# A change to a kernel

A Trainium2 kernel in raw Bass. Each change is traced through the code before it is run; then its result is given, and at the end why.

## The kernel

This version passes the check below. Parts that the changes do not touch are left out, as marked.

~~~python
from contextlib import ExitStack
import numpy as np
import concourse.bass as bass
from concourse import mybir
ALU = mybir.AluOpType
ACT = mybir.ActivationFunctionType
AX_X = mybir.AxisListType.X
F32 = mybir.dt.float32
F16 = mybir.dt.float16
BF16 = mybir.dt.bfloat16
I32 = mybir.dt.int32
U32 = mybir.dt.uint32
P = 128
def moe_gnn_program(nc, x, src, dst, edge_weight, gW1, gb1, gW2, gb2, geps, goffset, gscale,
                    Wr, br, ln_g, ln_b, W1, b1, W2, b2, sum_d):
    N, D = x.shape
    E = src.shape[0]
    NE, _, H = W1.shape
    KC, HC = D // P, H // P
    NT = (N + P - 1) // P
    LAST = N - (NT - 1) * P
    NB = NT
    EC = (E + P - 1) // P
    EFULL = E // P
    EREST = E - EFULL * P
    CH = (80, 104, 104, EC - 288)
    NCH = len(CH)
    HB = 8
    T0 = [sum(CH[:c]) for c in range(NCH)]
    SN = [-(-(C + NB - 1) // HB) * HB for C in CH]
    SB = [sum(SN[:c]) for c in range(NCH)]
    STEPS = sum(SN)
    CMAX = max(CH) + max(CH) % 2
    assert max(SN) <= P and all(t % HB == 0 for t in T0)
    RG = 20
    RING = 32
    LEAD = 2 * HB
    SWB = 3
    LAG = 5
    SR = 2 * HB
    PACK = 4
    KOFF = (NT // 2 + 1) * P
    BIG = float(1 << 20)
    SHIFT = 14
    LOW = 11
    XSCALE = 1024.0
    KTOP = 2
    LN_EPS, GNN_EPS = 1e-5, 1e-10
    RC = KTOP * NT
    FT = (N * KTOP + NE * (P - 1)) // P
    XR = 4
    FT += -FT % XR
    WSCALE = 32.0
    WE = 2 * KC * H
    assert WE == 2 * HC * D
    PREP2 = 3
    LATE = (4, 5, 6, 7, 3)
    G = 5
    assert NT % G == 0
    xl_d = nc.dram_tensor("xl_d", (N, 2 * D), F16, kind="Internal").ap()
    xn_d = nc.dram_tensor("xn_d", (N + P, D), F32, kind="Internal").ap()
    biasrow_d = nc.dram_tensor("biasrow_d", (3, (NE + 1) * D), BF16, kind="Internal").ap()
    with ExitStack() as ctx:
        def sb(name, shape, dt):
            return ctx.enter_context(nc.sbuf_tensor(name, shape, dt))
        def sem(name):
            return ctx.enter_context(nc.semaphore(name))
        bank = [ctx.enter_context(nc.psum_tensor(f"bank{i}", [P, 512], F32)) for i in range(8)]
        Wall = sb("Wall", [P, 2 * NE * WE], F16)
        RA = sb("RA", [P, (NT + 1) * D], F32)
        RB = sb("RB", [P, NT * D], F32)
# ... lines 72 to 74 left out
        def f32view(t, at, n):
            return t[:, 2 * at:2 * (at + n)].bitcast(F32)
        def w2_part(e, a, part):
            pieces = Wall[:, W2BASE + e * WE + a * 2 * H:W2BASE + e * WE + (a + 1) * 2 * H]
            return pieces.rearrange("p (c two d) -> p c two d", two=2, d=D)[:, :, part, :]
        w2f = W2BASE // 2
        x_in = f32view(Wall, w2f, NT * D).rearrange("p (t d) -> p t d", d=D)
# ... lines 82 to 114 left out
        PAY = 4
# ... lines 116 to 143 left out
        after = f32view(Wall, at, P).bitcast(F16)[0:NB, :]
# ... lines 145 to 169 left out
        SWF = SWB * HB * P
        TABF = STEPS + STEPS // PACK
        REPF = P
        XEARLY = (NT * D - SWF - TABF - REPF) // D
# ... lines 174 to 189 left out
        def w2_staged(a, load=0):
            return stages[load % 2][:, a * H:(a + 1) * H].rearrange("p (c d) -> p c d", d=D)
        aggT, h1T, xT = ([rec_all[:, (2 * k + q) * D:(2 * k + q + 1) * D] for q in range(2)] for k in range(3))
        ident = sb("ident", [P, P], F32)
# ... lines 194 to 211 left out
        BC = (NE + 1) * D // P
# ... lines 213 to 239 left out
        def rslice(k, n):
            return rt[:, 200 * k:200 * k + n]
        lg = rslice(0, NT * NE).rearrange("p (t e) -> p t e", e=NE)
        eq = rslice(1, NT * NE).rearrange("p (t e) -> p t e", e=NE)
# ... lines 244 to 257 left out
        SCH = RC // 5
# ... lines 259 to 270 left out
        place_mm = sem("place_mm")
        place_taken = sem("place_taken")
        eps_in = sem("eps_in")
        w_peak = sem("w_peak")
        w_rows = sem("w_rows")
        w_tops = sem("w_tops")
        scale_ready = sem("scale_ready")
        scale_mm = sem("scale_mm")
        hi_rows = sem("hi_rows")
        xl_rows = sem("xl_rows")
        sw_hi = sem("sw_hi")
        idx_out = sem("idx_out")
        idx_turned = sem("idx_turned")
        idx_back = sem("idx_back")
        idx_mm = sem("idx_mm")
        x1_cleared = sem("x1_cleared")
        x_early = sem("x_early")
        x_late = sem("x_late")
        stats_done = sem("stats_done")
        var_ready = sem("var_ready")
        root_done = sem("root_done")
        x1_done = sem("x1_done")
        hhi_done = sem("hhi_done")
        g_scaled = sem("g_scaled")
        small_in = sem("small_in")
        const_done = sem("const_done")
        dve_step = sem("dve_step")
        act_step = sem("act_step")
        pool_step = sem("pool_step")
        xl_done = sem("xl_done")
        eps_ready = sem("eps_ready")
        acc_set = sem("acc_set")
        xl_stored = sem("xl_stored")
        spare_zeroed = sem("spare_zeroed")
        counts_ready = sem("counts_ready")
        counts_mm = sem("counts_mm")
        ends_mm = sem("ends_mm")
        room_ready = sem("room_ready")
        past_ready = sem("past_ready")
        table_mm = sem("table_mm")
        bias_mm = sem("bias_mm")
        payload_set = sem("payload_set")
        steps_built = sem("steps_built")
        lanes_built = sem("lanes_built")
        words_built = sem("words_built")
        sort_mm = sem("sort_mm")
        recs_taken = sem("recs_taken")
        gathered = [sem(f"gathered{j}") for j in range(RING)]
        sw_built = sem("sw_built")
        agg_mm = sem("agg_mm")
        agg_added = sem("agg_added")
        staged = [sem(f"staged{k}") for k in range(2)]
        w_hi = sem("w_hi")
        w_done = sem("w_done")
        b1_mm = sem("b1_mm")
        mlp_in = sem("mlp_in")
        t_mm = sem("t_mm")
        t_out = sem("t_out")
        h1_mm = sem("h1_mm")
        h1_out = sem("h1_out")
        h2_mm = sem("h2_mm")
        h2_relu = sem("h2_relu")
        x_shift = sem("x_shift")
        centred = sem("centred")
        xn_coef = sem("xn_coef")
        norm_out = sem("norm_out")
        r_mm = sem("r_mm")
        r_out = sem("r_out")
        lg_mm = sem("lg_mm")
        top_ready = sem("top_ready")
        exp_done = sem("exp_done")
        pos_ready = sem("pos_ready")
        rows_stored = sem("rows_stored")
        slot_lo_built = sem("slot_lo_built")
        slot_hi_built = sem("slot_hi_built")
        slot_gate_built = sem("slot_gate_built")
        slots_mm = sem("slots_mm")
        slots_ready = sem("slots_ready")
        b2_in = sem("b2_in")
        b2_ready = sem("b2_ready")
        xs_in = [sem(f"xs_in{q}") for q in range(XR)]
        ft_mm = sem("ft_mm")
        fx_hi = sem("fx_hi")
        fx_split = sem("fx_split")
        up_mm = sem("up_mm")
        gelu_done = sem("gelu_done")
        h_split = sem("h_split")
        down_mm = sem("down_mm")
        y_half = sem("y_half")
        y_out = sem("y_out")
        y_free = sem("y_free")
        y_added = [sem(f"y_added{q}") for q in range(2)]
        block = ctx.enter_context(nc.Block())
        FULL = (NT - 1) * P
        STORES = 16 * 2 * (NT // G + 1)
        def groups(c):
            return (CH[c] + RG - 1) // RG
        def group_cols(c, k):
            return range(k * RG, min((k + 1) * RG, CH[c]))
        def sort_tick(c, k):
            return 1 + k * (CH[c] - 22) // CH[c + 1]
        def records_tick(c):
            return sort_tick(c, CH[c + 1] - 1) + 3
        def rank_ticks(c):
            n, whole = groups(c), CH[c - 2] if c > 1 else CH[0] - HB + 5
            gap = 3 if whole > 60 else 2
            m = gap * n
            names = ("total", "start", "base", "ends", "codes", "row", "spread", "place", "table", "take")
            ticks = (2, 4, 6, 9, 12, 15, 16, 18, 20, 23) if whole > 60 else (2, 3, 4, 5, 6, 7, 8, 9, 10, 11)
            at = dict(gap=gap, **{name: m + tick for name, tick in zip(names, ticks)})
            every = (whole - 6 - at["take"]) // n
            at.update(every=every, words=at["take"] + every * (n - 1) + 2)
            assert at["words"] <= whole - 3 and at["take"] - at["place"] <= 2 * every
            return at
        def part_of(i, first, every, n):
            k, off = divmod(i - first, every)
            return k if off == 0 and 0 <= k < n else None
        CONV = [(e, k, a) for e in range(NE) for k in range(2 if e < PREP2 else 1) for a in range(2)]
        CONV_LOAD = {}
        for e, k, a in CONV:
            CONV_LOAD.setdefault((e, k), len(CONV_LOAD))
        CONV_AT = {6 + (SN[-1] - 12) // 11 * (j // 2) + 5 * (j % 2): j for j in range(len(CONV))}
        assert max(CONV_AT) < SN[-1]
        def LATE_LOAD(g):
            return 2 * ((len(CONV_LOAD) + 1) // 2 + g)
        LATE_AT = {2 + 4 * j: j for j in range(2 * (len(LATE) - 1))}
        @block.sync
        def _(sp):
            sp.wait_ge(const_done, 1)
            for a, t in ((src, e_key), (dst, e_idx), (edge_weight, ew)):
                sp.dma_start(t[:, 0:EFULL], a[0:EFULL * P].rearrange("(p c) -> p c", c=EFULL)).then_inc(edges_in, 16)
            for a, t in ((src, e_key), (dst, e_idx), (edge_weight, ew)):
                sp.dma_start(t[0:EREST, EFULL:EC], a[EFULL * P:E].rearrange("(p c) -> p c", c=1)).then_inc(edges_in, 16)
            sp.wait_ge(const_done, 2)
            for g in range(NT // G):
                full = G - 1 if g == NT // G - 1 else G
                at = g * G * P
                sp.dma_start(x_in[:, G * g:G * g + full, :], x[at:at + full * P, :].rearrange("(t p) d -> p t d", p=P)
                             ).then_inc(x_group[g], 16)
            sp.dma_start(x_in[0:LAST, NT - 1, :], x[FULL:N, :]).then_inc(x_group[NT // G - 1], 16)
            sp.wait_ge(const_done, 3)
            sp.dma_start(eps1[:, :], geps.partition_broadcast(P)).then_inc(eps_in, 16)
            sp.dma_start(rows_in[0:64, :], b1.rearrange("e (c p) -> (e c) p", p=P)).then_inc(small_in, 16)
            sp.dma_start(rows_in[64:80, :], ln_g.rearrange("e (c p) -> (e c) p", p=P)).then_inc(small_in, 16)
            sp.dma_start(rows_in[80:96, :], ln_b.rearrange("e (c p) -> (e c) p", p=P)).then_inc(small_in, 16)
            sp.dma_start(rows_in[96:98, :], gb1.rearrange("(c p) -> c p", p=P)).then_inc(small_in, 16)
            sp.dma_start(Wr_sb[:, :, :], Wr.rearrange("(c p) e -> p c e", p=P)).then_inc(small_in, 16)
            sp.dma_start(br_bc[:, :], br.partition_broadcast(P)).then_inc(small_in, 16)
            sp.dma_start(b2raw[:, 0:BC - KC], b2.rearrange("e d -> (e d)").rearrange("(p c) -> p c", p=P)).then_inc(b2_in, 16)
            sp.dma_start(b2raw[:, BC - KC:BC], gb2.rearrange("(p c) -> p c", p=P)).then_inc(b2_in, 16)
            for g in range(NT // G):
                sp.wait_ge(xl_done, G * (g + 1))
                full = G - 1 if g == NT // G - 1 else G
                at = g * G * P
                sp.dma_start(xl_d[at:at + full * P, :].rearrange("(t p) d -> p t d", p=P), x_parts[:, G * g:G * g + full, :]
                             ).then_inc(xl_stored, 16)
            sp.dma_start(xl_d[FULL:N, :], x_parts[0:LAST, NT - 1, :]).then_inc(xl_stored, 16)
            zrow = zero_h[:, :].bitcast(F32)
            for rows in (xn_d, sum_d):
                for h in range(KC):
                    sp.dma_start(rows[N:N + P, h * P:(h + 1) * P], zrow).then_inc(spare_zeroed, 16)
            sp.wait_ge(xl_stored, 16 * (NT // G + 1))
            sp.wait_ge(acc_set, NT // G)
            sp.dma_start(gw1, gW1.rearrange("(c p) n -> p c n", p=P)).then_inc(mlp_in, 16)
            sp.dma_start(gw2, gW2.rearrange("(c p) n -> p c n", p=P)).then_inc(mlp_in, 16)
            sp.dma_start(gsc_bc, gscale.partition_broadcast(P)).then_inc(mlp_in, 16)
            sp.dma_start(gof_bc, goffset.partition_broadcast(P)).then_inc(mlp_in, 16)
            sp.dma_start(x1[:, 0:XEARLY, :], x[0:XEARLY * P, :].rearrange("(t p) d -> p t d", p=P)).then_inc(x_early, 16)
            sp.wait_ge(b2_ready, 1)
            sp.dma_start(biasrow_d[:, 0:NE * D].rearrange("k (p c) -> p k c", p=P), b2parts[:, :, 0:BC - KC]).then_inc(b2_in, 16)
            sp.dma_start(biasrow_d[:, NE * D:].rearrange("k (p c) -> p k c", p=P), b2parts[:, :, BC - KC:BC]).then_inc(b2_in, 16)
            sp.wait_ge(b2_in, 64)
            sp.dma_start(gb2_rows, biasrow_d[:, NE * D:]).then_inc(mlp_in, 16)
            sp.wait_ge(payload_set, 1)
            sp.wait_ge(bias_mm, 2)
            def load_w1(e, n):
                sp.dma_start(stages[n % 2].rearrange("p (c h) -> p c h", c=KC),
                             W1[e, :, :].rearrange("(c p) h -> p c h", p=P)).then_inc(staged[n % 2], 16)
            def load_w2(e, n):
                sp.dma_start(stages[n % 2].rearrange("p (c d) -> p c d", c=HC),
                             W2[e, :, :].rearrange("(c p) d -> p c d", p=P)).then_inc(staged[n % 2], 16)
            for (e, k), n in CONV_LOAD.items():
                if n == 1:
                    sp.wait_ge(recs_taken, NCH)
                if n >= 2:
                    sp.wait_ge(w_done, 2 * (n - 1))
                if k == 0:
                    load_w1(e, n)
                else:
                    load_w2(e, n)
            sp.wait_ge(x1_cleared, 1)
# ... lines 462 to 481 left out
        def _(pool):
            steps = [0]
            def link(ins):
                steps[0] += 1
                ins.then_inc(pool_step, 1)
                pool.wait_ge(pool_step, steps[0])
# ... lines 488 to 540 left out
            for c in range(NCH):
                pool.wait_ge(recs_taken, c + 1)
                for t in range(T0[c], T0[c] + CH[c]):
                    if t >= RING:
                        of = max(k for k in range(NCH) if T0[k] <= t - RING)
                        k = t - RING - T0[of]
                        pool.wait_ge(agg_mm, SB[of] + (SN[of] if k == CH[of] - 1 else k + NB))
                    pool.indirect_dma_start(
                        out=ring[:, t % RING * 2 * D:(t % RING + 1) * 2 * D], out_offset=None, in_=xl_d,
# ... lines 550 to 570 left out
            def node_rows(t):
                return bass.IndirectOffsetOnAxis(ap=slot_tok[:, t:t + 1].bitcast(U32), axis=0)
            def gather(t):
                pool.indirect_dma_start(out=xs[t % XR], out_offset=None, in_=xn_d, in_offset=node_rows(t)
                                        ).then_inc(xs_in[t % XR], 16)
            for t in range(XR):
                gather(t)
            for t in range(FT):
                if t + XR < FT:
                    pool.wait_ge(ft_mm, 2 + t + 1)
                    gather(t + XR)
                pool.wait_ge(y_out, 2 + t + 1)
                if t:
                    pool.wait_ge(y_added[(t - 1) % 2], 16 * ((t - 1) // 2 + 1))
                    pool.sem_inc(y_free, 1)
                pool.indirect_dma_start(out=sum_d, out_offset=node_rows(t), in_=ysb[t % 2], in_offset=None,
                                        compute_op=ALU.add).then_inc(y_added[t % 2], 16)
        @block.tensor
        def _(pe):
            mm = nc.tensor.matmul
            pe.nop().then_inc(ft_mm, 2)
            pe.nop().then_inc(up_mm, 4)
            pe.nop().then_inc(down_mm, 2)
            pe.wait_ge(const_done, 3)
            misc = bank[7]
            ranks = bank[6]
            one_h32 = one_h[0:32, :]
            def column_counts(c, k):
                pe.wait_ge(oh_built, sum(groups(j) for j in range(c)) + k + 1)
                for t in group_cols(c, k):
                    m = mm(ranks[0:NB, t:t + 1], e_oh[c % 2][:, :, t], one_h[:, 0:1], start=True, stop=True)
                m.then_inc(col_counts, 1)
            def starts_of_blocks(c):
                pe.wait_ge(totals_ready, c + 1)
                mm(ranks[0:NB, 160:161], above[0:NB, 0:NB], incl[:, CH[c] - 1:CH[c]], start=True, stop=True).then_inc(block_starts, 1)
            def ends_of_pairs(c):
                pe.wait_ge(pairs_ready, c + 1)
                mm(ranks[0:NB, 164:165], upto[0:NB, 0:NB], pairs_n, start=True, stop=True).then_inc(pair_ends, 1)
            def row_of_codes(c):
                pe.wait_ge(codes_ready, c + 1)
                mm(ranks[0:1, 192:192 + SN[c]], down_h, sel[:, 0:SN[c]], start=True, stop=True)
                mm(ranks[0:1, 320:320 + SN[c]], delta_h, sel[:, 0:SN[c]], start=True, stop=True)
                mm(ranks[0:SN[c], 450:451], sel[:, 0:SN[c]], delta_h, start=True, stop=True).then_inc(code_row, 1)
            def places(c, k):
                n = sum(groups(j) for j in range(c)) + k
                cols = group_cols(c, k)
                w = len(cols) * NB
                pe.wait_ge(spread_built, n + 1)
                if n >= 2:
                    pe.wait_ge(place_taken, n - 1)
                o = bank[4 + n % 2][:, 0:w].rearrange("p (b t) -> p b t", b=NB)
                mm(o, above_big[:, :], e_oh[c % 2][:, :, cols[0]:cols[-1] + 1], start=True, stop=False)
                mm(o, unit_h, spread_d[n % 3][:, :, 0:len(cols)], start=False, stop=True).then_inc(place_mm, 1)
            def rank_part(c, i):
                at = rank_ticks(c)
                k = part_of(i, 2, at["gap"], groups(c))
                if k is not None:
                    column_counts(c, k)
                if i == at["start"]:
                    starts_of_blocks(c)
                if i == at["ends"]:
                    ends_of_pairs(c)
                if i == at["row"]:
                    row_of_codes(c)
                k = part_of(i, at["place"], at["every"], groups(c))
                if k is not None:
                    places(c, k)
            def sort_step(c, k):
                n, s = T0[c] + k, (T0[c] + k) % SR
                if n % HB == 0:
                    pe.wait_ge(lanes_built, n // HB + 1)
                pe.wait_ge(words_built, n + 1)
                if c and k == 0:
                    pe.wait_ge(idx_out, c)
                mm(bank[0][:, 0:PAY * SN[c]], lo_hot[:, n // HB % 2, n % HB // 2, :, n % 2],
                   hi_word[:, s, 0:2 * SN[c]].bitcast(F16), start=k == 0, stop=k == CH[c] - 1).then_inc(sort_mm, 1)
            def turn_indices(c):
                pe.wait_ge(idx_out, c + 1)
                nc.tensor.transpose(misc[0:SN[c], 0:P], idx_s[:, 0:SN[c]], ident[:, :]).then_inc(idx_turned, 1)
            def indices_by_tile(c):
                pe.wait_ge(idx_back, c + 1)
                mm(misc[:, P:P + CH[c]], idx_t[0:SN[c], :], tile_hot[c % 2][0:SN[c], 0:CH[c]], start=True, stop=True).then_inc(idx_mm, 1)
            words = {}
            def ring_slot(c, i):
                h, k = divmod(SB[c] + i, PACK)
                if k == 0:
                    if i == 0:
                        pe.wait_ge(steps_ready, c + 1)
                    words[h] = nc.s_assert_within(pe.value_load(slot_tab[0:1, h:h + 1]), min_val=0, max_val=RING ** PACK - 1,
                                                  skip_runtime_bounds_check_because="a word holds PACK slots of the ring")
                return (words[h] // RING ** k) % RING * (2 * D)
            def agg_step(c, i):
                n = SB[c] + i
                at = pe.snap(ring_slot(c, i))
                pe.wait_ge(sw_built, n + 1)
                if n >= 3:
                    pe.wait_ge(agg_added, n - 2)
                if i < CH[c]:
                    t = T0[c] + i
                    pe.wait_ge(gathered[t % RING], 16 * (t // RING + 1))
                o = bank[1 + n % 3][:, 0:D]
                high, low = (Sw[:, n // HB % SWB, k, n % HB // 2, :, n % 2] for k in range(2))
                mm(o, high, ring[:, bass.ds(at, D)], start=True, stop=False)
                mm(o, low, ring[:, bass.ds(at, D)], start=False, stop=False)
                mm(o, high, ring[:, bass.ds(at + D, D)], start=False, stop=True).then_inc(agg_mm, 1)
            def ln_b_product(j):
                e, k, a = CONV[j]
                load = CONV_LOAD[e, k]
                pe.wait_ge(staged[load % 2], 16 * (load // 2 + 1))
                if j:
                    pe.wait_ge(w_done, j)
                for hc in range(HC // 2):
                    for kc in range(KC):
                        w = kc * H + (HC // 2 * a + hc) * P
                        m = mm(misc[:, hc:hc + 1], stages[load % 2][:, w:w + P],
                               biasT[:, 80 + KC * e + kc:81 + KC * e + kc], start=kc == 0, stop=kc == KC - 1)
                m.then_inc(b1_mm, 1)
            for k in range(groups(0)):
                column_counts(0, k)
            starts_of_blocks(0)
            pe.wait_ge(w_peak, 1)
            mm(misc[0:1, 0:P], w_max[:, 0:1], ident[:, :], start=True, stop=True).then_inc(w_rows, 1)
            ends_of_pairs(0)
            pe.wait_ge(w_tops, 1)
            mm(misc[:, 200:201], ones[0:1, :], w_top, start=True, stop=True).then_inc(scale_mm, 1)
            row_of_codes(0)
            pe.wait_ge(const_done, 4)
            for k in range(groups(0)):
                places(0, k)
            pe.wait_ge(small_in, 96)
            pe.wait_ge(scale_ready, 1)
            nc.tensor.transpose(misc[:, 0:P], rows_in, ident[:, :]).then_inc(bias_mm, 1)
            for i in range(CH[0]):
                sort_step(0, i)
                if i >= HB:
                    rank_part(1, i - HB)
            pe.wait_ge(bias_mm, 2)
            turn_indices(0)
            indices_by_tile(0)
            for c in range(NCH):
                k = 0
                for i in range(SN[c]):
                    agg_step(c, i)
                    if c + 1 < NCH:
                        while k < CH[c + 1] and sort_tick(c, min(k + LAG, CH[c + 1] - 1)) < i:
                            sort_step(c + 1, k)
                            k += 1
                        if i == records_tick(c) + 1:
                            turn_indices(c + 1)
                        if i == records_tick(c) + 3:
                            indices_by_tile(c + 1)
                    if c + 2 < NCH:
                        rank_part(c + 2, i)
                    if c + 1 == NCH and i + 1 in CONV_AT and CONV[CONV_AT[i + 1]][1] == 0:
                        ln_b_product(CONV_AT[i + 1])
            pe.wait_ge(agg_added, STEPS)
            pe.wait_ge(mlp_in, 80)
            for n in range(-2, NT + 2 * G + 3):
                t = n + 2
                if 0 <= t < NT:
                    if t >= 2:
                        pe.wait_ge(t_out, t - 1)
                    for kc in range(KC):
                        m = nc.tensor.transpose(bank[t % 2][:, kc * P:kc * P + P], acc[:, t, kc * P:kc * P + P], ident[:, :])
                    m.then_inc(t_mm, 1)
                t = n - 2 * G - 2
                if 0 <= t < NT:
                    pe.wait_ge(norm_out, t + 1)
                    if t >= 2:
                        pe.wait_ge(r_out, t - 1)
                    for kc in range(KC):
                        m = nc.tensor.transpose(bank[5 + t % 2][:, kc * P:kc * P + P], xn[:, t, kc * P:kc * P + P], ident[:, :])
                    m.then_inc(r_mm, 1)
                t = n + 1
                if 0 <= t < NT:
                    pe.wait_ge(t_out, t + 1)
                    if t >= 2:
                        pe.wait_ge(h1_out, KC * (t - 1))
                    for oc in range(KC):
                        for kc in range(KC):
                            m = mm(bank[2 + t % 2][:, oc * P:oc * P + P], gw1[:, kc, oc * P:oc * P + P],
                                   aggT[t % 2][:, kc * P:kc * P + P], start=kc == 0, stop=kc == KC - 1)
                    m.then_inc(h1_mm, 1)
                t = n
                if 0 <= t < NT:
                    pe.wait_ge(h1_out, KC * (t + 1))
                    if t >= 1:
                        pe.wait_ge(h2_relu, t)
                    mm(bank[4][:, 0:D], one_b[:, :], gb2_rows, start=True, stop=False)
                    for kc in range(KC):
                        m = mm(bank[4][:, 0:D], h1T[t % 2][:, kc * P:kc * P + P], gw2[:, kc, :],
                               start=False, stop=kc == KC - 1)
                    m.then_inc(h2_mm, 1)
                t = n - 2 * G - 3
                if 0 <= t < NT:
                    pe.wait_ge(r_out, t + 1)
# ... lines 767 to 787 left out
            def turn(t, q, n):
                pe.wait_ge(xs_in[q], 16 * n)
                pe.wait_ge(fx_split, t + 1)
                for kc in range(KC):
                    m = nc.tensor.transpose(bank[6 + q % 2][:, kc * P:kc * P + P], xs[q][:, kc * P:kc * P + P], ident[:, :])
                m.then_inc(ft_mm, 1)
            def experts(group):
                word = pe.value_load(exp_tab[0:1, bass.ds(group, 1)], min_val=0, max_val=NE ** (XR + 1) - 1)
                return [(word // NE ** k) % NE for k in range(XR + 1)]
            def up(t, q, ex):
                e = pe.snap(ex * WE)
# ... lines 799 to 847 left out
        def _(act):
            act.nop().then_inc(gelu_done, 4)
            def root(nth, lo, hi):
                act.wait_ge(var_ready, nth)
                act.activation(rstd[:, lo:hi], lnt[:, 2, lo:hi], ACT.Sqrt).then_inc(root_done, 1)
            def rows_high(lo, hi):
                for t in range(lo, hi):
                    act.wait_ge(xl_rows, t + 1)
                    act.activation(x_parts[:, t, 0:D], x_in[:, t, :], ACT.Copy).then_inc(hi_rows, 1)
# ... lines 857 to 863 left out
            def words(n):
                act.wait_ge(steps_built, n // HB + 1)
                S = SN[max(c for c in range(NCH) if T0[c] <= n)]
                for k in range(2):
                    last = act.activation(hi_word[:, n % SR, k * S:(k + 1) * S], hi_hot[:, n // HB % 2, n % HB // 2, 0:S, n % 2],
                                          ACT.Copy, scale=pay[k][:, n:n + 1])
                last.then_inc(words_built, 1)
            def sw_low(n):
                act.wait_ge(sw_hi, n // HB + 1)
                high, low = (Sw[:, n // HB % SWB, k, n % HB // 2, :, n % 2] for k in range(2))
                act.activation(low, high, ACT.Copy,
                               scale=rec_r[:, n:n + 1]).then_inc(sw_built, 1)
# ... lines 876 to 885 left out
            for c in range(NCH - 1):
                k = 0
                for i in range(SN[c]):
                    while k < CH[c + 1] and sort_tick(c, k) <= i:
                        words(T0[c + 1] + k)
                        k += 1
                    if SB[c] + i + LEAD < STEPS:
                        sw_low(SB[c] + i + LEAD)
            def w1_high(e, a, load):
                act.wait_ge(staged[load % 2], 16 * (load // 2 + 1))
                if e == NE - 1:
                    assert load % 2 == 0
                    act.wait_ge(w_done, 2 * load)
                act.activation(Wall[:, e * WE + a * H:e * WE + (a + 1) * H], stages[load % 2][:, a * H:(a + 1) * H], ACT.Copy,
                               scale=biasT[:, 64 + KC * e + a:65 + KC * e + a]).then_inc(w_hi, 1)
            def w2_high(e, a, load):
                act.wait_ge(staged[load % 2], 16 * (load // 2 + 1))
                act.activation(w2_part(e, a, 0), w2_staged(a, load), ACT.Copy, scale=WSCALE).then_inc(w_hi, 1)
# ... lines 904 to 914 left out
            def late(j):
                w2_high(LATE[j // 2], j % 2, LATE_LOAD(j // 2))
            act.wait_ge(agg_added, STEPS)
            for n in range(-2, NT + 2 * G + 3):
                t = n + 2
# ... lines 920 to 938 left out
                t = n
                if t > 0 and t % G == 0 and t <= NT + G:
                    g = t // G - 1
                    root(3 + g, G * max(g - 1, 0), min(G * (g + 1), NT))
# ... lines 943 to 962 left out
            def x_high(t, q):
                act.wait_ge(ft_mm, 2 + t + 1)
                act.wait_ge(up_mm, 2 * t + 2)
                act.activation(xhi[q], bank[6 + q][:, 0:D], ACT.Copy).then_inc(fx_hi, 1)
            def expert_word(group):
                return act.value_load(exp_tab[0:1, bass.ds(group, 1)], min_val=0, max_val=NE ** (XR + 1) - 1)
            def gelu(t, q, word, k):
                e = act.snap((word // NE ** k) % NE * HC)
                act.wait_ge(h_split, t + 1)
                for hb in range(2):
                    act.wait_ge(up_mm, 4 + 2 * t + hb + 1)
                    for hc in range(HC // 2 * hb, HC // 2 * (hb + 1)):
                        m = act.activation(h32[q][:, hc * P:hc * P + P], bank[2 * q + hb][:, (hc % 4) * P:(hc % 4) * P + P],
                                           ACT.Gelu, bias=b1T[:, bass.ds(e + hc, 1)], scale=1.0 / WSCALE)
                    m.then_inc(gelu_done, 1)
# ... lines 978 to 991 left out
        def _(dve):
            steps = [0]
            def link(ins):
                steps[0] += 1
                ins.then_inc(dve_step, 1)
                dve.wait_ge(dve_step, steps[0])
# ... lines 998 to 1006 left out
            def column_hots(c, k):
                cols = group_cols(c, k)
                n, c0 = len(cols), T0[c] + k * RG
                number = blk_rep[:, :, 0:n] if c else iota_h[:, 0:NB].rearrange("p (b a) -> p b a", a=1).to_broadcast([P, NB, n])
                dve.tensor_tensor(e_oh[c % 2][:, :, cols[0]:cols[-1] + 1], number,
                                  blk_h[:, c0:c0 + n].rearrange("p (a t) -> p a t", a=1).to_broadcast([P, NB, n]),
                                  ALU.is_equal).then_inc(oh_built, 1)
            def totals(c):
                C = CH[c]
                dve.wait_ge(col_counts, sum(groups(j) for j in range(c + 1)))
                link(dve.tensor_tensor_scan(incl[:, 0:C], ones[0:NB, 0:C], ranks[0:NB, 0:C], 0.0, ALU.mult, ALU.add))
                dve.nop().then_inc(totals_ready, 1)
            def bases(c):
                C = CH[c]
# ... lines 1021 to 1034 left out
            def codes(c):
                C, S = CH[c], SN[c]
# ... lines 1037 to 1051 left out
            def step_table(c):
                C, S = CH[c], SN[c]
# ... lines 1054 to 1070 left out
            def spread(c, k):
                cols = group_cols(c, k)
                n, w = sum(groups(j) for j in range(c)) + k, len(cols)
                if n >= 3:
                    dve.wait_ge(place_mm, n - 2)
                own = own_rep[:, :, 0:w] if c else own_h.rearrange("p (b a) -> p b a", a=1).to_broadcast([N2, NB, w])
                dve.tensor_tensor(spread_d[n % 3][:, :, 0:w], own,
                                  base_h[:, cols[0]:cols[-1] + 1].rearrange("p (a t) -> p a t", a=1).to_broadcast([N2, NB, w]),
                                  ALU.mult).then_inc(spread_built, 1)
            def take_places(c, k):
                cols = group_cols(c, k)
                n, w = sum(groups(j) for j in range(c)) + k, len(cols)
                dve.wait_ge(place_mm, n + 1)
                dve.tensor_reduce(pos_f[:, cols[0]:cols[-1] + 1], bank[4 + n % 2][:, 0:w * NB].rearrange("p (b t) -> p t b", b=NB),
                                  AX_X, ALU.max).then_inc(place_taken, 1)
            def lanes(c):
                C, c0 = CH[c], T0[c]
                dve.wait_ge(place_taken, sum(groups(j) for j in range(c + 1)))
                link(dve.tensor_scalar(pos_i[:, 0:C], pos_f[:, 0:C], -BIG, None, ALU.add))
                link(dve.tensor_scalar(pos_j[:, 0:C], pos_i[:, 0:C], P - 1, None, ALU.bitwise_and))
                link(dve.tensor_scalar(lane_h[:, c0:c0 + C], pos_j[:, 0:C], float(P), None, ALU.add))
                link(dve.tensor_scalar(pos_j[:, 0:C], pos_i[:, 0:C], 7, P - 1, ALU.arith_shift_right, ALU.bitwise_and))
                link(dve.tensor_scalar(pos_i[:, 0:C], pos_i[:, 0:C], SHIFT, None, ALU.arith_shift_right))
                link(dve.scalar_tensor_tensor(out=step_h[:, c0:c0 + C], in0=pos_j[:, 0:C], scalar=float(P), in1=pos_i[:, 0:C],
                                              op0=ALU.add, op1=ALU.add))
# ... lines 1096 to 1116 left out
            def moments(lo, hi):
                m0, v0, m1, v1 = (stats[:, lo:hi, k] for k in (1, 2, 4, 5))
                mean, dev, var = (lnt[:, k, lo:hi] for k in range(3))
                link(dve.tensor_tensor(mean, m0, m1, ALU.add))
                link(dve.tensor_tensor(dev, m0, m1, ALU.subtract))
                link(dve.tensor_tensor(var, v0, v1, ALU.add))
                link(dve.scalar_tensor_tensor(out=dev, in0=dev, scalar=0.25, in1=dev, op0=ALU.mult, op1=ALU.mult))
                link(dve.scalar_tensor_tensor(out=var, in0=var, scalar=1.0 / D, in1=dev, op0=ALU.mult, op1=ALU.add))
            def refine(r_, v_, tmp):
                link(dve.reciprocal(r_, r_))
                link(dve.tensor_tensor(tmp, r_, r_, ALU.mult))
                link(dve.scalar_tensor_tensor(out=tmp, in0=tmp, scalar=-0.5, in1=v_, op0=ALU.mult, op1=ALU.mult))
                link(dve.scalar_tensor_tensor(out=r_, in0=tmp, scalar=1.5, in1=r_, op0=ALU.add, op1=ALU.mult))
            def coefficients(nth, lo, hi):
                dve.wait_ge(root_done, nth)
                refine(rstd[:, lo:hi], lnt[:, 2, lo:hi], lnt[:, 1, lo:hi])
                link(dve.scalar_tensor_tensor(out=nmr[:, lo:hi], in0=lnt[:, 0, lo:hi], scalar=-0.5, in1=rstd[:, lo:hi],
                                              op0=ALU.mult, op1=ALU.mult))
            for k in range(groups(0)):
                column_hots(0, k)
            def node_and_index(at):
                link(dve.tensor_scalar(blk_i[:, at], e_key[:, at], P - 1, None, ALU.bitwise_and))
                dve.tensor_scalar(pay_h[0][:, at, 1], blk_i[:, at], float(P), None, ALU.add)
                link(dve.tensor_scalar(off_zero[:, at], e_idx[:, at], float(KOFF), float(P), ALU.is_ge, ALU.mult))
                dve.scalar_tensor_tensor(out=pay_h[1][:, at, 1], in0=e_idx[:, at], scalar=-float(KOFF), in1=off_zero[:, at],
                                         op0=ALU.add, op1=ALU.add)
            def weight_halves(at):
                link(dve.tensor_scalar(w_s[:, at], ew[:, at], w_scale[:, 0:1], None, ALU.mult))
                link(dve.tensor_copy(pay_h[0][:, at, 0], w_s[:, at]))
                link(dve.tensor_tensor(pay_h[1][:, at, 0], w_s[:, at], pay_h[0][:, at, 0], ALU.subtract))
# ... lines 1147 to 1172 left out
            def row_moments(h, lo, hi):
                for t in range(lo, hi):
                    if t % G == 0:
                        dve.wait_ge(x_group[t // G], 32 if t // G == NT // G - 1 else 16)
                    dve.bn_stats(stats[:, t, :], x_in[:, t, :]).then_inc(stats_done, 1)
                dve.wait_ge(stats_done, hi)
                moments(lo, hi)
                link(dve.tensor_scalar(lnt[:, 2, lo:hi], lnt[:, 2, lo:hi], LN_EPS, None, ALU.add))
                dve.nop().then_inc(var_ready, 1)
            row_moments(0, 0, 2 * G)
            step_table(0)
            for k in range(groups(0)):
                if k >= 3:
                    spread(0, k)
                take_places(0, k)
            lanes(0)
            def normalised(nth, lo, hi):
                coefficients(nth, lo, hi)
                link(dve.tensor_scalar(rstd[:, lo:hi], rstd[:, lo:hi], XSCALE, None, ALU.mult))
                link(dve.tensor_scalar(nmr[:, lo:hi], nmr[:, lo:hi], XSCALE, None, ALU.mult))
                for t in range(lo, hi):
                    dve.tensor_scalar(x_in[:, t, :], x_in[:, t, :], rstd[:, t:t + 1], nmr[:, t:t + 1], ALU.mult, ALU.add
                                      ).then_inc(xl_rows, 1)
            def sort_batch(j, w):
                n, s = j * HB, j % 2
                c = max(k for k in range(NCH) if T0[k] <= n)
                h = (w + 1) // 2
                number = lambda rows: rep[:, 0:rows, :].rearrange("p (a n) c -> p a n c", a=1).to_broadcast([P, h, rows, 2])
                along = lambda a, rows: (a[:, n:n + 2 * h].rearrange("p (h a c) -> p h a c", a=1, c=2)
                                         .to_broadcast([P, h, rows, 2]))
                if j >= 2:
                    dve.wait_ge(sort_mm, n - HB)
                dve.tensor_tensor(hi_hot[:, s, 0:h, 0:SN[c], :], number(SN[c]), along(step_h, SN[c]), ALU.is_equal
                                  ).then_inc(steps_built, 1)
                dve.tensor_tensor(lo_hot[:, s, 0:h, :, :], number(P), along(lane_h, P), ALU.is_equal).then_inc(lanes_built, 1)
            def records(c):
                S, at = SN[c], slice(SB[c], SB[c] + SN[c])
                dve.wait_ge(sort_mm, T0[c] + CH[c])
                sorted_halves = bank[0][:, 0:PAY * S].rearrange("p (k n two) -> p k n two", k=2, two=2)
                node, high, index, low = (sorted_halves[:, k, :, 1 - h] for k in range(2) for h in range(2))
                if c:
                    dve.wait_ge(idx_turned, c)
                dve.tensor_copy(idx_s[:, 0:S], index)
                dve.tensor_copy(rec_w[:, at], high)
                dve.tensor_copy(rec_key[:, at], node)
                link(dve.tensor_copy(step_f[:, 0:S], low))
                dve.nop().then_inc(idx_out, 1)
                link(dve.scalar_tensor_tensor(out=rec_r[:, at], in0=rec_w[:, at], scalar=0.0, in1=rec_w[:, at],
                                              op0=ALU.is_equal, op1=ALU.add))
                link(dve.reciprocal(rec_r[:, at], rec_r[:, at]))
                link(dve.tensor_tensor(rec_r[:, at], rec_r[:, at], step_f[:, 0:S], ALU.mult))
            def indices_back(c):
                dve.wait_ge(idx_turned, c + 1)
                dve.wait_ge(steps_ready, c + 1)
                link(dve.tensor_copy(idx_t[0:SN[c], :], bank[7][0:SN[c], 0:P]))
                dve.nop().then_inc(idx_back, 1)
            def indices(c):
                C, c0 = CH[c], T0[c]
                dve.wait_ge(idx_mm, c + 1)
                link(dve.tensor_scalar(step_f[:, 0:C], bank[7][:, P:P + C], 0.0, -float(P), ALU.is_gt, ALU.mult))
                link(dve.scalar_tensor_tensor(out=rec_i[:, c0:c0 + C], in0=bank[7][:, P:P + C], scalar=float(KOFF), in1=step_f[:, 0:C],
                                              op0=ALU.add, op1=ALU.add))
                dve.nop().then_inc(recs_taken, 1)
            normalised(1, 0, 2 * G)
            dve.wait_ge(const_done, 5)
            for n in range(CH[0]):
                if n == HB:
                    row_moments(1, 2 * G, NT)
                    node_and_index(rest)
                    normalised(2, 2 * G, NT)
                    weight_halves(rest)
                    dve.nop().then_inc(payload_set, 1)
                    dve.wait_ge(const_done, 6)
                if n >= HB:
                    rank_part(1, n - HB)
                if n % HB == 0:
                    sort_batch(n // HB, HB)
            dve.wait_ge(xl_rows, NT)
            dve.wait_ge(eps_ready, 1)
            for g in range(NT // G):
                rows = slice(G * g, G * (g + 1))
                dve.tensor_scalar(acc[:, rows, :], x_in[:, rows, :], eps1[:, 0:1], None, ALU.mult).then_inc(acc_set, 1)
            records(0)
            indices_back(0)
            indices(0)
            def sw_batch(j):
                n, s = j * HB, j % SWB
                number = rep.rearrange("p (a n) c -> p a n c", a=1).to_broadcast([P, HB // 2, P, 2])
                along = lambda a: (a[:, n:n + HB].rearrange("p (h a c) -> p h a c", a=1, c=2)
                                   .to_broadcast([P, HB // 2, P, 2]))
                if j >= SWB:
                    dve.wait_ge(agg_mm, (j - SWB + 1) * HB)
                high = Sw[:, s, 0, :, :, :]
                link(dve.tensor_tensor(high, number, along(rec_key), ALU.is_equal))
                dve.tensor_tensor(high, high, along(rec_w), ALU.mult).then_inc(sw_hi, 1)
            def rows_of(n):
                return nc.s_assert_within(dve.value_load(blk_tab[0:1, n:n + 1]), min_val=0, max_val=NB * D,
                                          skip_runtime_bounds_check_because="a step's block is one of NB or the one after them")
            def agg_add(n, at):
                dve.wait_ge(agg_mm, n + 1)
                if n:
                    dve.wait_ge(agg_added, n)
                a = RA[:, bass.ds(at, D)]
                dve.tensor_tensor(a, a, bank[1 + n % 3][:, 0:D], ALU.add).then_inc(agg_added, 1)
            def w1_low(j):
                e, k, a = CONV[j]
                dve.wait_ge(w_hi, j + 1)
                dve.scalar_tensor_tensor(out=Wall[:, e * WE + (KC + a) * H:e * WE + (KC + a + 1) * H],
                                         in0=stages[CONV_LOAD[e, k] % 2][:, a * H:(a + 1) * H], scalar=biasT[:, 64 + KC * e + a:65 + KC * e + a],
                                         in1=Wall[:, e * WE + a * H:e * WE + (a + 1) * H],
                                         op0=ALU.mult, op1=ALU.subtract)
                dve.wait_ge(b1_mm, 2 * e + a + 1)
                at = e * HC + a * (HC // 2)
                dve.tensor_tensor(b1T[:, at:at + HC // 2], biasT[:, at:at + HC // 2],
                                  bank[7][:, 0:HC // 2], ALU.add).then_inc(w_done, 1)
            def w2_low(e, a, n, load):
                dve.wait_ge(w_hi, n + 1)
                dve.scalar_tensor_tensor(out=w2_part(e, a, 1), in0=w2_staged(a, load), scalar=WSCALE, in1=w2_part(e, a, 0),
                                         op0=ALU.mult, op1=ALU.subtract).then_inc(w_done, 1)
            def late(j):
                w2_low(LATE[j // 2], j % 2, len(CONV) + j, 0)
            dve.wait_ge(acc_set, NT // G)
            link(dve.memset(RA[:, NT * D:], 0.0))
            for j in range(LEAD // HB):
                sw_batch(j)
            for c in range(NCH):
                k = 0
                for i in range(SN[c]):
                    if c + 2 < NCH:
                        rank_part(c + 2, i)
                    if c + 1 < NCH:
                        while k < CH[c + 1] and sort_tick(c, k) - 1 <= i:
                            sort_batch((T0[c + 1] + k) // HB, min(HB, CH[c + 1] - k))
                            k += HB
                        if i == records_tick(c):
                            records(c + 1)
                        if i == records_tick(c) + 2:
                            indices_back(c + 1)
                        if i == records_tick(c) + 4:
                            indices(c + 1)
                    at = rows_of(SB[c] + i)
                    if (SB[c] + i) % HB == 0 and SB[c] + i + LEAD < STEPS:
                        sw_batch((SB[c] + i + LEAD) // HB)
                    agg_add(SB[c] + i, at)
                    if c + 1 == NCH and i in CONV_AT:
                        e, k2, a = CONV[CONV_AT[i]]
                        if k2 == 0:
                            w1_low(CONV_AT[i])
                        else:
                            w2_low(e, a, CONV_AT[i], CONV_LOAD[e, k2])
                if c == 0:
                    dve.wait_ge(b2_in, 32)
                    link(dve.tensor_scalar(b2raw[:, 0:BC - KC], b2raw[:, 0:BC - KC], WSCALE, None, ALU.mult))
                    for part in range(3):
                        link(dve.tensor_copy(b2parts[:, part, :], b2raw[:, :]))
                        if part < 2:
                            link(dve.tensor_tensor(b2raw[:, :], b2raw[:, :], b2parts[:, part, :], ALU.subtract))
                    dve.nop().then_inc(b2_ready, 1)
                    dve.wait_ge(bias_mm, 2)
                    link(dve.tensor_scalar(biasT[:, 64:80], biasT[:, 64:80], WSCALE, None, ALU.mult))
                    dve.nop().then_inc(g_scaled, 1)
            dve.wait_ge(agg_mm, STEPS)
            link(dve.memset(x1[:, NT - 1, :], 0.0))
            dve.nop().then_inc(x1_cleared, 1)
            dve.wait_ge(mlp_in, 80)
            nstat = NT
            def row_stats(rows, t):
                dve.bn_stats(stats[:, t, :], rows[:, t, :]).then_inc(stats_done, 1)
            for n in range(NT + G + 1):
                u = n - G
                if n > 0 and n % G == 0:
                    g = n // G - 1
                    coefficients(3 + g, G * max(g - 1, 0), min(G * (g + 1), NT))
                    if g:
                        dve.nop().then_inc(xn_coef, 1)
                if 0 <= u < NT:
                    dve.scalar_tensor_tensor(out=h2[:, u, :], in0=h2[:, u, :], scalar=mean1[:, u:u + 1], in1=gsc_bc,
                                             op0=ALU.subtract, op1=ALU.mult).then_inc(centred, 1)
                if 0 <= u < NT:
                    dve.wait_ge(centred, u + 1)
                    dve.wait_ge(x_shift, u // G + 1)
                    dve.scalar_tensor_tensor(out=x1[:, u, :], in0=h2[:, u, :], scalar=rstd[:, u:u + 1], in1=x1[:, u, :],
                                             op0=ALU.mult, op1=ALU.add).then_inc(x1_done, 1)
                    dve.wait_ge(x1_done, u + 1)
                    row_stats(x1, u)
                    nstat += 1
                if n in LATE_AT:
                    late(LATE_AT[n])
                if n < NT:
                    dve.wait_ge(h2_relu, n + 1)
                    row_stats(h2, n)
                    nstat += 1
                if n % G == G - 1:
                    g = n // G
                    dve.wait_ge(stats_done, nstat)
                    moments(G * max(g - 1, 0), min(G * (g + 1), NT))
                    if g < NT // G:
                        w = slice(G * g, G * (g + 1))
                        link(dve.tensor_scalar(mean1[:, w], lnt[:, 0, w], 0.5, None, ALU.mult))
# ... lines 1372 to 1384 left out
            def place(nth, B, T, oh, cum, work, S, pos, table, misc=bank[7]):
# ... lines 1386 to 1415 left out
                link(dve.tensor_scalar(table, misc[0:1, 128:128 + S], float(B - 1), None, ALU.min))
                return table
            dve.wait_ge(lg_mm, NT)
            bc_e = lambda a: a.rearrange("p (t a) -> p t a", a=1).to_broadcast([P, NT, NE])
# ... lines 1420 to 1476 left out
            def x_low(t, q):
                dve.wait_ge(fx_hi, t + 1)
                dve.wait_ge(up_mm, 2 * t + 2)
                dve.tensor_tensor(xlo[q], bank[6 + q][:, 0:D], xhi[q], ALU.subtract).then_inc(fx_split, 1)
            def h_parts(t, q):
                dve.wait_ge(gelu_done, 4 + 2 * t + 2)
                dve.wait_ge(down_mm, t + 1)
                dve.tensor_copy(hhi[q], h32[q]).then_inc(hhi_done, 1)
                dve.wait_ge(hhi_done, t + 1)
                dve.tensor_tensor(hlo[q], h32[q], hhi[q], ALU.subtract).then_inc(h_split, 1)
            def y_rows(t, q):
                dve.wait_ge(down_mm, 2 + t + 1)
                dve.wait_ge(y_free, t + 1)
                g = slot_gate[:, bass.ds(t, 1)]
                dve.tensor_scalar(ysb[q], bank[4 + q][:, D:2 * D], g, None, ALU.mult).then_inc(y_half, 1)
                dve.wait_ge(y_half, t + 1)
                dve.scalar_tensor_tensor(out=ysb[q], in0=bank[4 + q][:, 0:D], scalar=g, in1=ysb[q],
                                         op0=ALU.mult, op1=ALU.add).then_inc(y_out, 1)
# ... lines 1495 to 1505 left out
_OUT = ((3125, 256), "float32")
_SPARE = 128
def kernel(**inputs):
# ... lines 1509 to 1513 left out
    for name, a in inputs.items():
        a = np.ascontiguousarray(a)
        arrays[f"in_{name}"] = a
        args.append(nc.dram_tensor(f"in_{name}", a.shape, mybir.dt.from_np(a.dtype), kind="ExternalInput").ap())
    out = nc.dram_tensor("out_dram", (_OUT[0][0] + _SPARE, _OUT[0][1]), F32, kind="ExternalOutput").ap()
    moe_gnn_program(nc, *args, out)
    r = _run(nc, [arrays], core_ids=[0])
    return r.results[0]["out_dram"][:_OUT[0][0]]
~~~

## The check

Each version is built for the chip and then run in the instruction-level simulator with its race detector on. The run must end, and the outputs must be finite and agree with the reference within bounds. A version can fail by a data race, a semaphore race, a deadlock, NaN or inf, wrong values, a read of memory that it has not written, or a refusal by the build. The simulator fills memory that was never written with NaN and refuses most reads of bytes that still belong to an earlier tile.

## Change 1, to the kernel above

~~~diff
--- before.py
+++ after.py
@@ -363,6 +363,8 @@
         block = ctx.enter_context(nc.Block())
         FULL = (NT - 1) * P
         STORES = 16 * 2 * (NT // G + 1)
+        def agg_out(n):
+            return bank[1 + n // 2 % 3][:, n % 2 * D:(n % 2 + 1) * D]
         def groups(c):
             return (CH[c] + RG - 1) // RG
         def group_cols(c, k):
@@ -663,12 +665,12 @@
                 n = SB[c] + i
                 at = pe.snap(ring_slot(c, i))
                 pe.wait_ge(sw_built, n + 1)
-                if n >= 3:
-                    pe.wait_ge(agg_added, n - 2)
+                if n % 2 == 0 and n >= 6:
+                    pe.wait_ge(agg_added, n - 4)
                 if i < CH[c]:
                     t = T0[c] + i
                     pe.wait_ge(gathered[t % RING], 16 * (t // RING + 1))
-                o = bank[1 + n % 3][:, 0:D]
+                o = agg_out(n)
                 high, low = (Sw[:, n // HB % SWB, k, n % HB // 2, :, n % 2] for k in range(2))
                 mm(o, high, ring[:, bass.ds(at, D)], start=True, stop=False)
                 mm(o, low, ring[:, bass.ds(at, D)], start=False, stop=False)
@@ -1269,11 +1271,12 @@
                 return nc.s_assert_within(dve.value_load(blk_tab[0:1, n:n + 1]), min_val=0, max_val=NB * D,
                                           skip_runtime_bounds_check_because="a step's block is one of NB or the one after them")
             def agg_add(n, at):
-                dve.wait_ge(agg_mm, n + 1)
+                if n % 2 == 0:
+                    dve.wait_ge(agg_mm, n + 2)
                 if n:
                     dve.wait_ge(agg_added, n)
                 a = RA[:, bass.ds(at, D)]
-                dve.tensor_tensor(a, a, bank[1 + n % 3][:, 0:D], ALU.add).then_inc(agg_added, 1)
+                dve.tensor_tensor(a, a, agg_out(n), ALU.add).then_inc(agg_added, 1)
             def w1_low(j):
                 e, k, a = CONV[j]
                 dve.wait_ge(w_hi, j + 1)
~~~

### Trace

1. The diff, hunk by hunk.
   - New helper `agg_out(n)`: bank `1 + n // 2 % 3`, columns `n % 2 * D` to `(n % 2 + 1) * D`, so banks 1 to 3, two steps per bank.
   - `agg_step`: the wait on `agg_added` now stands only at even n >= 6, with value n - 4. The output `o` becomes `agg_out(n)`.
   - `agg_add`: the wait on `agg_mm` now stands only at even n, with value n + 2. The second operand becomes `agg_out(n)`.

2. Shape and bank of the new operand. `_OUT` gives D = 256, so the halves are columns 0:256 and 256:512 of a `[P, 512]` F32 bank. That is exactly 2 KiB, and neither half crosses the bank. VectorE still has one PSUM input and one SBUF input. Both uses call the same helper, defined before the engine blocks, with the same n (`SB[c] + i`).

3. Does the second group of a pair destroy the first? Step 0 writes bank 1 columns 0:256 with `start=True`, then adds twice. Step 1 then opens columns 256:512 of bank 1 with `start=True`. The Trainium skill's PSUM page says such a start clears the written-bits of the whole 2 KiB bank but leaves the data. All three products of step 0 precede step 1 on TensorE, whose matmuls complete in program order. No later product accumulates into the first half, so its sum stands. The groups are consecutive, never interleaved.

4. Can VectorE read a half while TensorE writes the other? The same page makes a shared bank and quadrant a collision even at disjoint columns.
   - n = 0: waits `agg_mm` >= 2, so steps 0 and 1 are complete; bank 1 is quiet. n = 1 has no wait, but the same queue already saw 2.
   - n = 2: waits 4, bank 2. n = 4: waits 6, bank 3.
   - n = 100: waits 102, bank 1 + 50 % 3 = 3, with 101 in the same bank.
   The readers are therefore behind both writers of their bank.

5. Reuse of a bank by TensorE. n = 6 returns to bank 1 and waits `agg_added` >= 2, so adds 0 and 1 are finished. n = 7 stands behind that wait. n = 100 waits 96, which covers adds 0 to 95; bank 3 was last used by 94 and 95. n = 5 is still a first use (bank 3). Each add waits `agg_added` >= n before it issues, so the count names the first adds without a gap. Nothing can reach the count in another order.

6. Is there always a partner for an even step? Each `SN[c]` is rounded up to a multiple of `HB` = 8, so every `SB[c]` and `STEPS` are even. A pair never straddles a chunk, and the last even n waits for exactly `STEPS`. No wait exceeds the total.

7. Deadlock: add n (even) now needs TensorE's step n + 1, hence everything TensorE does in iteration n after its step. Does anything there need VectorE work placed after add n? VectorE runs `rank_part`, `sort_batch`, `records`, `indices_back`, `indices` and `sw_batch` before `agg_add`; only the weight conversion follows.
   - `sort_step(c + 1, k)` is issued when the tick of k + 5 (or of the last) is below i. Its lanes come at tick(k) - 1 and its words from ScalarE at tick(k), both before i.
   - `turn_indices` at R + 1 needs `records` at R. `indices_by_tile` at R + 3 needs `indices_back` at R + 2. `indices` at R + 4 follows both.
   - In the rank ticks, TensorE's start, ends, row and place follow VectorE's total, base, codes and spread. `places` k needs the take of k - 2; the assert `take - place <= 2 * every` puts that at the same iteration or earlier. The same iteration is enough if the take sits in VectorE's `rank_part`, which precedes the add. The body of that `rank_part` is left out, so its exact ticks stay unread.

8. Step n + 1's own waits. `sw_built` >= n + 2 comes from `sw_low(n + 1)` at ScalarE iteration n - 15, whose high half VectorE issued at or before n - 15. `sw_batch(j)` at iteration 8j - 16 waits `agg_mm` >= 8j - 16, already past. For t = 40 in chunk 0 the gather waits `agg_mm` 8 + 25 = 33, less than 40. At i = 31 of a new chunk it needs `SN` of the former, also past. The pool loop waits on `agg_mm`, not on `agg_added`. Records for a chunk are taken at about `CH` - 15 of the former one, ahead of its end.

9. The weight products in the last chunk. TensorE issues `ln_b_product(j)` one iteration before `CONV_AT`'s tick, and it waits `w_done` >= j. That needs conversion j - 1, which follows its own add at an earlier tick: offsets are 6, 11, then 6 plus the spacing. Even when the preceding iteration is even, for example j = 1 at iteration 10, conversion 0 followed add 6. VectorE reaches it because add 6 needs only step 7. The staged load n waits `w_done` 2(n - 1), older still. The spacing depends on `E`, which no printed line states, but all 22 keys must lie below `SN[-1]` for the passing assert. With a last chunk like the others it is about 10. No cycle appears.

10. TensorE may now run up to two or three steps further ahead of the adds. Does another access lean on the old distance? Bank 0 is held by `idx_out`, banks 4 and 5 by `place_taken`, bank 7 by `idx_out`, `idx_back`, `w_done` and, for the first weight product, `gathered` (Pool gathers for the last chunk only after `recs_taken`), and `Sw` reuse by `agg_mm`. Bank 6 writes follow `oh_built`, `totals_ready`, `pairs_ready` and `codes_ready`. After the loop TensorE waits `agg_added` `STEPS` before transposing into banks 0 and 1. VectorE's knowledge of TensorE at each add is equal or greater than before.

11. Numerically each step adds the same product to the same `RA` columns in the same order. The riskiest new access is the first-half read of a bank shared with a second group. It is closed by `dve.wait_ge(agg_mm, n + 2)` on one side and `pe.wait_ge(agg_added, n - 4)` on the other. The remaining doubt is a tick inside the omitted `rank_part`. The forecast is a pass.

Verdict before the run: it passes the check (chance of passing: 92 in 100).

### Result

The version passed the check. It also gave the right result on a Trainium2 chip.

## Why change 1 passed

A near version failed with a data race:

~~~text
PsumBankConflict: PSUM bank conflict (core 0): PE WRITE(bank1) and the earlier DVE READ(bank1) both use PSUM bank 1, partitions 0-31, and nothing orders them: the earlier instruction is DVE instruction #259 and engine PE is only synchronized with DVE instructions through #254.
Prior Instruction I-22447 : DVE TensorTensor out=[dt.float32@RA_set:R[DVE_tmp_22450][[6656, 128], [1, 256]]] in=[dt.float32@RA_set:R[DVE_tmp_22450][[6656, 128], [1, 256]], dt.float32@bank1_set:[[512, 128], [1, 256]]] op=AluOpType.add  update:S[agg_added]++1
[cut]
~~~

From that version to this one:

~~~diff
--- before.py
+++ after.py
@@ -364,8 +364,6 @@
         FULL = (NT - 1) * P
         STORES = 16 * 2 * (NT // G + 1)
-        AGG = 6
         def agg_out(n):
-            k = n % AGG
-            return bank[1 + k % 3][:, k // 3 * D:(k // 3 + 1) * D]
+            return bank[1 + n // 2 % 3][:, n % 2 * D:(n % 2 + 1) * D]
         def groups(c):
             return (CH[c] + RG - 1) // RG
@@ -668,6 +666,6 @@
                 at = pe.snap(ring_slot(c, i))
                 pe.wait_ge(sw_built, n + 1)
-                if n >= AGG:
-                    pe.wait_ge(agg_added, n - AGG + 1)
+                if n % 2 == 0 and n >= 6:
+                    pe.wait_ge(agg_added, n - 4)
                 if i < CH[c]:
                     t = T0[c] + i
@@ -1274,5 +1272,6 @@
                                           skip_runtime_bounds_check_because="a step's block is one of NB or the one after them")
             def agg_add(n, at):
-                dve.wait_ge(agg_mm, n + 1)
+                if n % 2 == 0:
+                    dve.wait_ge(agg_mm, n + 2)
                 if n:
                     dve.wait_ge(agg_added, n)
~~~

The easiest place to break was that two steps now share one PSUM bank while VectorE drains it. The deciding rule is from the Trainium skill's PSUM page: two engines collide on one bank and quadrant even at disjoint columns. `if n % 2 == 0: dve.wait_ge(agg_mm, n + 2)` keeps both adds of a pair behind both writers, and `pe.wait_ge(agg_added, n - 4)` keeps the next writer of that bank behind both adds. At n = 6, bank 1 waits for 2 adds; step 7 stands behind the same wait.

The near version put steps n and n + 3 in one bank through `bank[1 + k % 3]` and `k // 3 * D`. Step 3 writes bank 1 columns 256:512 with no `agg_added` wait, since `if n >= AGG` starts at 6. Add 0 waits only for `agg_mm` 1 and reads columns 0:256. That fits the message: PE WRITE(bank1) against an earlier DVE READ(bank1) of 256 columns at offset 0, with nothing ordering them. The message does not name the PE instruction, so step 3 against add 0 is the likely pair. Step 6 waited for one add only, which leaves add 3 on the same bank open too.

The starting kernel gave each bank one step and waited `n - 2`, which covered its last reader.

Sharing a bank is also sound for sums: the pair's groups run one after the other, so the second start clears written-bits, not data.

The trace in hindsight. The forecast was right. Steps 4 and 5 decided it, by treating the whole bank as the unit and recounting both waits; step 6 closed the partner of the last even step through the rounding of `SN` to `HB`. One sentence in step 7 is too strong: "only the weight conversion follows". After the last add of chunk 0 VectorE also runs the `b2raw` block, up to `dve.nop().then_inc(g_scaled, 1)`. This does no harm, because `SN[0]` is even: that last add is odd, and no even add has its partner step across that block. 

Step 7 left the ticks inside `rank_part` unread, and step 9 took a spacing of about 10 although `E` is not printed. The passing run settles both doubts about a deadlock for this input. Step 7 did not test the wait `dve.wait_ge(sort_mm, n - HB)` in `sort_batch`; the run shows no hang there.

To carry over. When several accumulation steps are packed into one PSUM bank and quadrant, check the waits per bank and quadrant rather than per column range: the reader must follow every earlier writer there, and the next writer must follow every reader.
